# Reordering of the first two half-image steps: residual loads, Z splits, low-part subtractions moved from GpSimd to VectorE, and pooling ahead

A Trainium2 kernel in raw Bass, reviewed for correctness before it was run.

## The reference

~~~python
import numpy as np
import jax
import jax.numpy as jnp
def _softmax(x, axis=-1):
    return jax.nn.softmax(x, axis=axis)
def _gelu(x):
    return jax.nn.gelu(x, approximate=True)
def _silu(x):
    return jax.nn.silu(x)
def _sigmoid(x):
    return jax.nn.sigmoid(x)
def _layernorm(x, axis=-1, eps=1e-5):
    m = jnp.mean(x, axis=axis, keepdims=True)
    v = jnp.var(x, axis=axis, keepdims=True)
    return (x - m) / jnp.sqrt(v + eps)
def _scatter_add(tgt, idx, src, axis=0):
    return tgt.at[idx].add(src)
def _segment_sum(src, seg, n):
    return jax.ops.segment_sum(src, seg, n)
kernel_name = 'mk_conv_seq_d1_conv_nchw1024_6e6e71'
def setup_inputs(seed: int = 0):
    np.random.seed(seed)
    _w = jnp.asarray
    def _rec_inputs():
        import jax
        import jax.numpy as jnp
        _gk = jax.random.key(seed)
        x = -0.000125 + 0.9999 * jax.random.normal(jax.random.fold_in(_gk, 1), (32, 1024, 32, 32), jnp.float32)
        return x
    x = _rec_inputs()
    def _L0_conv_setup():
        import jax, jax.numpy as jnp
        import numpy as np
        HPLANES = 256
        def _maxpool2(x):
            B, C, H, W = x.shape
            return x.reshape(B, C, H // 2, 2, W // 2, 2).max(axis=(3, 5))
        key = jax.random.key(seed)
        ks = jax.random.split(key, 5)
        B, C, H, W = (32, 1024, 32, 32)
        hp = HPLANES
        std = 0.01
        return {'x': jax.random.normal(ks[0], (B, C, H, W), jnp.float32), 'theta_w': jax.random.normal(ks[1], (hp, C), jnp.float32) * std, 'theta_b': jnp.zeros((hp,), jnp.float32), 'phi_w': jax.random.normal(ks[2], (hp, C), jnp.float32) * std, 'phi_b': jnp.zeros((hp,), jnp.float32), 'g_w': jax.random.normal(ks[3], (hp, C), jnp.float32) * std, 'g_b': jnp.zeros((hp,), jnp.float32), 'z_w': jax.random.normal(ks[4], (C, hp), jnp.float32) * std, 'z_b': jnp.zeros((C,), jnp.float32)}
    _L0_conv_all = _L0_conv_setup()
    _L0_conv_in = {k: v for k, v in _L0_conv_all.items() if k in ('theta_w', 'theta_b', 'phi_w', 'phi_b', 'g_w', 'g_b', 'z_w', 'z_b', )}
    del _L0_conv_all
    return {
        "x": x,
        "L0_conv_theta_w": _L0_conv_in["theta_w"],
        "L0_conv_theta_b": _L0_conv_in["theta_b"],
        "L0_conv_phi_w": _L0_conv_in["phi_w"],
        "L0_conv_phi_b": _L0_conv_in["phi_b"],
        "L0_conv_g_w": _L0_conv_in["g_w"],
        "L0_conv_g_b": _L0_conv_in["g_b"],
        "L0_conv_z_w": _L0_conv_in["z_w"],
        "L0_conv_z_b": _L0_conv_in["z_b"],
    }
def reference(x, L0_conv_theta_w, L0_conv_theta_b, L0_conv_phi_w, L0_conv_phi_b, L0_conv_g_w, L0_conv_g_b, L0_conv_z_w, L0_conv_z_b):
    import jax
    import jax.numpy as jnp
    def _L0_conv_ref(x, theta_w, theta_b, phi_w, phi_b, g_w, g_b, z_w, z_b):
        import jax, jax.numpy as jnp
        import numpy as np
        HPLANES = 256
        def _maxpool2(x):
            B, C, H, W = x.shape
            return x.reshape(B, C, H // 2, 2, W // 2, 2).max(axis=(3, 5))
        B, C, H, W = x.shape
        hp = theta_w.shape[0]
        q = jnp.einsum('bchw,dc->bdhw', x, theta_w) + theta_b[None, :, None, None]
        q = q.reshape(B, hp, H * W)
        xpool = _maxpool2(x)
        k = jnp.einsum('bchw,dc->bdhw', xpool, phi_w) + phi_b[None, :, None, None]
        k = k.reshape(B, hp, -1)
        v = jnp.einsum('bchw,dc->bdhw', xpool, g_w) + g_b[None, :, None, None]
        v = v.reshape(B, hp, -1)
        qk = jnp.einsum('bdn,bdm->bnm', q, k) * hp ** (-0.5)
        p = jax.nn.softmax(qk, axis=-1)
        vp = jnp.einsum('bdm,bnm->bdn', v, p)
        vp = vp.reshape(B, hp, H, W)
        out = jnp.einsum('bdhw,cd->bchw', vp, z_w) + z_b[None, :, None, None]
        return out + x
    def _gn(v, G=32, eps=1e-5):
        B_, C_, H_, W_ = v.shape
        g = v.reshape(B_, G, C_ // G, H_, W_)
        m = jnp.mean(g, axis=(2, 3, 4), keepdims=True)
        s = jnp.var(g, axis=(2, 3, 4), keepdims=True)
        return ((g - m) / jnp.sqrt(s + eps)).reshape(v.shape)
    def _ln_c(v, eps=1e-6):
        m = jnp.mean(v, axis=1, keepdims=True)
        s = jnp.var(v, axis=1, keepdims=True)
        return (v - m) / jnp.sqrt(s + eps)
    def _ln_t(v, eps=1e-5):
        m = jnp.mean(v, axis=-1, keepdims=True)
        s = jnp.var(v, axis=-1, keepdims=True)
        return (v - m) / jnp.sqrt(s + eps)
    def _to_tokens(v):
        B_, C_, H_, W_ = v.shape
        return v.reshape(B_, C_, H_ * W_).transpose(0, 2, 1)
    def _from_tokens(t, like):
        B_, C_, H_, W_ = like.shape
        return t.transpose(0, 2, 1).reshape(B_, C_, H_, W_)
    x = _L0_conv_ref(x, L0_conv_theta_w, L0_conv_theta_b, L0_conv_phi_w, L0_conv_phi_b, L0_conv_g_w, L0_conv_g_b, L0_conv_z_w, L0_conv_z_b)
    return x
_drawn_inputs = setup_inputs
def setup_inputs(seed=0):
    import zlib
    import numpy as np
    out = dict(_drawn_inputs(seed))
    spreads = {'L0_conv_theta_b': (0.0, 0.8),
     'L0_conv_phi_b': (0.0, 0.8),
     'L0_conv_g_b': (0.0, 0.467),
     'L0_conv_z_b': (0.0, 0.1)}
    factors = {'L0_conv_theta_w': 8.0, 'L0_conv_phi_w': 8.0}
    for name, (base, spread) in spreads.items():
        noise = np.random.default_rng([zlib.crc32(name.encode()), seed]).standard_normal(out[name].shape)
        drawn = base * np.exp(spread * noise) if base else spread * noise
        out[name] = jnp.asarray(drawn.astype(out[name].dtype))
    for name, factor in factors.items():
        out[name] = (out[name] * factor).astype(out[name].dtype)
    return out
~~~

## The kernel before

This version passed the check below.

Parts that the change does not touch are left out, as marked.

~~~python
import concourse.bass as bass
from concourse import mybir
from contextlib import ExitStack
P = 128
Q = 32
IMAGES = 32
C = 1024
D = 256
SIDE = 32
N = SIDE * SIDE
M = N // 4
KT = C // P
DT = D // P
MT = M // P
H = N // 2
MH = M // 2
NT = H // P
HALVES = 2 * IMAGES
PERIOD = 2
FIRST = 2
TAIL = 4
TURNS = (HALVES - FIRST - TAIL) // PERIOD
CH = 4
KC = KT // CH
XB = 4
XS = 4
SCALE = float(D) ** -0.5
PIECES = 4
WP = KT * D // PIECES
THETA, PHI, G = range(3)
TH_B, PH_B, G_B, Z_B = 0, DT, 2 * DT, 3 * DT
NB = 3 * DT + KT
HI, LO = 0, 1
PRODUCTS = ((HI, HI), (HI, LO), (LO, HI))
HB = H // 2
TB = KT // 2
# ... lines 37 to 39 left out
SPLITS = ((B11, T3), (T1, T4 + 1), (T3, T1))
P1, P2, P6, P5, P7, P3, P4 = range(7)
A_TOP, U_TOP, C11, V_BOT, C22, C12, C21 = range(7)
SUMS = 14
STILL = 192
def non_local_block(nc, x, theta_wt, phi_wt, g_wt, z_wt, biases, out):
    f32 = mybir.dt.float32
    f32r = mybir.dt.float32r
    ALU = mybir.AluOpType
    ACT = mybir.ActivationFunctionType
    AX = mybir.AxisListType
# ... lines 51 to 54 left out
    with ExitStack() as ctx:
        def sb(name, shape, dt):
            return ctx.enter_context(nc.sbuf_tensor(name, shape, dt))
        def sem(name):
            return ctx.enter_context(nc.semaphore(name))
# ... lines 60 to 87 left out
        bank = [ctx.enter_context(nc.psum_tensor(f"bank{i}", [P, 512], f32)) for i in range(8)]
# ... lines 89 to 160 left out
        def exists(turn, s, ahead):
            return not isinstance(turn, int) or PERIOD * turn + s + ahead < HALVES
        def begun(turn, s, least):
            return not isinstance(turn, int) or PERIOD * turn + s >= least
        def upto(turn, s, each, more):
# ... lines 166 to 178 left out
        def _(sp):
            def load_x(turn, s, c):
                if begun(turn, s, 1):
                    if isinstance(turn, int):
                        sp.wait_ge(pooled_done, upto(turn, s, CH, c + 1 - XB))
                    sp.wait_ge(x_ready, upto(turn, s, CH, c + 1 - XB))
                sp.dma_start(x_chunk(s, c)[:, :, :], x_v[image_of(turn, s), s % 2, :, c * KC:(c + 1) * KC, :]).then_inc(
                    x_loaded[(CH * s + c) % XB], 16)
            def load_weights(i, p):
                sp.dma_start(staged(i, p).rearrange("p (k d) -> p k d", d=D), weights_dram[i][p]).then_inc(w_loaded[i][p], 16)
            def load_top(turn, s):
                if begun(turn, s, 2):
                    sp.wait_ge(top_stored[s % 2], turn * (PERIOD // 2 * 32) + 32 * (s // 2))
                else:
                    sp.wait_ge(w_ready, ((THETA, G)[s] + 1) * PIECES)
                for j in (1, 0):
                    sp.dma_start(x_top[s % 2][:, 2 * j:2 * j + 2, :], x_v[image_of(turn, s), s % 2, :, 2 * j:2 * j + 2, :]).then_inc(
                        top_loaded[s % 2][j], 16)
            def load_bot(turn, s):
                for j in range(2):
                    if begun(turn, s, 1):
                        sp.wait_ge(bot_stored[j], upto(turn, s, 16, 0))
                    else:
                        sp.wait_ge(z_ready, 7)
                    sp.dma_start(x_bot[:, 2 * j:2 * j + 2, :], x_v[image_of(turn, s), s % 2, :, TB + 2 * j:TB + 2 * j + 2, :]).then_inc(
                        bot_loaded[j], 16)
            def store_top(turn, s):
                for j in range(2):
                    sp.wait_ge(o_added, upto(turn, s, SUMS, 2 * C12 + j + 1))
                    sp.dma_start(out_v[image_of(turn, s), s % 2, :, 2 * j:2 * j + 2, :], x_top[s % 2][:, 2 * j:2 * j + 2, :]).then_inc(
                        top_stored[s % 2], 16)
            def store_bot(turn, s):
                for j in range(2):
                    sp.wait_ge(o_added, upto(turn, s, SUMS, 2 * C21 + j + 1))
                    sp.dma_start(out_v[image_of(turn, s), s % 2, :, TB + 2 * j:TB + 2 * j + 2, :], x_bot[:, 2 * j:2 * j + 2, :]).then_inc(
                        bot_stored[j], 16)
            load_weights(THETA, 0)
# ... lines 216 to 219 left out
                load_x(0, 0, c)
            for p in range(PIECES):
                load_weights(PHI, p)
            for c in range(CH):
                load_x(0, 1, c)
            for p in range(PIECES):
                load_weights(G, p)
            for p in range(PIECES):
                sp.dma_start(x_bot[:, p, :], z_dram[p // 2, p % 2]).then_inc(z_loaded[p], 16)
            for c in range(CH):
                load_x(0, 2, c)
            def step(turn, s):
                load_top(turn, s)
                if begun(turn, s, 1):
                    load_bot(turn, s - 1)
                if exists(turn, s, 3):
                    for c in range(CH - 1):
                        load_x(turn, s + 3, c)
                if begun(turn, s, 1):
                    store_top(turn, s - 1)
                if exists(turn, s, 3):
                    load_x(turn, s + 3, CH - 1)
                if begun(turn, s, 1):
                    store_bot(turn, s - 1)
            steps(sp, step)
            last = FIRST + TAIL - 1
            load_bot(TURNS, last)
            store_top(TURNS, last)
            store_bot(TURNS, last)
            for j in range(2):
                sp.wait_ge(top_stored[j], IMAGES * 32)
                sp.wait_ge(bot_stored[j], HALVES * 16)
        @block.scalar
        def _(act):
            act.dma_start(bias[:, :], biases).then_inc(bias_loaded, 16)
            def hi_weights(i, p):
                act.wait_ge(w_loaded[i][p], 16)
                nc.scalar.activation(piece(i, p, HI), staged(i, p), ACT.Copy,
                                     scale=SCALE if i == PHI else 1.0).then_inc(w_hi, 1)
            def hi_x(turn, s, c):
                act.wait_ge(x_loaded[(CH * s + c) % XB], chunk_loads(turn, s, c))
                if begun(turn, s, 1) or c >= XS:
                    act.wait_ge(x_used, upto(turn, s, CH, c + 1 - XS))
                nc.scalar.activation(flat(x_split(s, c)[HI]), flat(x_chunk(s, c)), ACT.Copy).then_inc(x_hi, 1)
            def hi_pooled(turn, s, source):
                act.wait_ge(pooled_done, upto(turn, s, CH, CH))
                nc.scalar.activation(xp[HI][:, :, (s % 2) * MH:(s % 2 + 1) * MH], source, ACT.Copy).then_inc(xp_hi, 1)
            def hi_q(turn, s):
                for m in range(DT):
                    if m < DT - 1:
                        act.wait_ge(q_done, upto(turn, s, DT - 1, m + 1))
                    else:
                        act.wait_ge(x_used, upto(turn, s, CH, CH))
                    nc.scalar.activation(q[HI][:, m, :], q_banks(turn, s)[m][:, :], ACT.Identity,
                                         bias=bias[:, TH_B + m:TH_B + m + 1]).then_inc(q_hi, 1)
            def hi_k(image):
                act.wait_ge(k_done, image + 1)
                for m in range(DT):
                    nc.scalar.activation(k[HI][:, m, :], k_bank[:, m * M:(m + 1) * M], ACT.Identity,
                                         bias=phi_bias[:, m:m + 1]).then_inc(k_hi, 1)
            def hi_v(image):
                act.wait_ge(v_done, image + 1)
                nc.scalar.activation(flat(vt[HI]), v_bank[:, :], ACT.Copy).then_inc(v_hi, 1)
            def copy_att(turn, s):
                for m in range(DT):
                    act.wait_ge(a_done, upto(turn, s, DT, m + 1))
                    nc.scalar.activation(att_f[:, m:m + 3:2, :], a_bank[m][:, :].rearrange("p (j n) -> p j n", n=HB), ACT.Identity,
                                         bias=bias[:, G_B + m:G_B + m + 1]).then_inc(att_copied, 1)
            def hi_att(turn, s, group):
                if group:
                    act.wait_ge(t_done, upto(turn, s, 4, 2 + group))
                else:
                    act.wait_ge(att_copied, upto(turn, s, DT, DT))
                a, b = SPLITS[group]
                nc.scalar.activation(att[HI][:, a:b, :], att_f[:, a:b, :], ACT.Copy).then_inc(att_hi, 1)
            def add_bias(tile, i):
                return nc.scalar.activation(tile, tile, ACT.Identity, bias=bias[:, Z_B + i:Z_B + i + 1])
            def bias_top(turn, s):
                for j in range(2):
                    act.wait_ge(top_loaded[s % 2][j], turn * (PERIOD // 2 * 16) + 16 * (s // 2 + 1))
                    for i in (2 * j, 2 * j + 1):
                        last = add_bias(x_top[s % 2][:, i, :], i)
                    last.then_inc(top_ready, 1)
            def bias_bot(turn, s):
                for j in range(2):
                    act.wait_ge(bot_loaded[j], upto(turn, s, 16, 16))
                    for i in (2 * j, 2 * j + 1):
                        last = add_bias(x_bot[:, i, :], TB + i)
                    last.then_inc(bot_ready, 1)
            def hi_z(i, source, scale=1.0):
                nc.scalar.activation(zw[HI][:, i, :], source, ACT.Copy, scale=scale).then_inc(z_hi, 1)
            hi_weights(THETA, 0)
            hi_x(0, 0, 0)
# ... lines 313 to 320 left out
            hi_x(0, 1, 1)
            act.wait_ge(bias_loaded, 16)
            hi_q(0, 0)
            hi_x(0, 1, 2)
            hi_pooled(0, 1, pt_raw[:, :, :].rearrange("p a (b n) -> p (a b) n", n=MH))
            hi_x(0, 1, 3)
            for p in range(PIECES):
                hi_weights(G, p)
            for i, p in ((A11, 0), (A12, 1), (A22N, 3)):
                act.wait_ge(z_loaded[p], 16)
                hi_z(i, x_bot[:, p, :], -1.0 if i == A22N else 1.0)
            hi_x(0, 2, 0)
            for n, i in enumerate((S1, S3)):
                act.wait_ge(z_sum, n + 1)
                hi_z(i, z_sums(n))
            act.wait_ge(phi_bias_ready, 1)
            hi_k(0)
            for n, i in ((2, S2), (3, S4)):
                act.wait_ge(z_sum, n + 1)
                hi_z(i, z_sums(n))
            hi_x(0, 2, 1)
            def exps(turn, s):
                for i in range(NT):
                    if i % 2 == 0:
                        act.wait_ge(max_ready, upto(turn, s, 2, i // 2 + 1))
                    nc.scalar.activation(probs[:, i, :], s_bank[i // 2][:, (i % 2) * M:(i % 2 + 1) * M], ACT.Exp,
                                         bias=negmax[:, i:i + 1], accum_out=rowsum[:, i:i + 1]).then_inc(exp_done, 1)
            def normalize(turn, s):
                act.wait_ge(inv_done, upto(turn, s, 1, 1))
                for i in range(NT):
                    nc.scalar.activation(probs[:, i, :], probs[:, i, :], ACT.Copy, scale=rowinv[:, i:i + 1]).then_inc(p_ready, 1)
            def hi_pt(turn, s):
                act.wait_ge(pt_raw_done, upto(turn, s, P // Q, P // Q))
                nc.scalar.activation(flat(pt[HI]), flat(pt_raw), ACT.Copy).then_inc(pt_hi, 1)
            def step_first(turn, s):
                exps(turn, s)
                normalize(turn, s)
                hi_v(image_of(turn, s))
                hi_x(turn, s + 2, 2)
                hi_q(turn, s + 1)
                bias_top(turn, s)
                hi_pt(turn, s)
                hi_x(turn, s + 2, 3)
                exps(turn, s + 1)
                act.wait_ge(z_ready, 7)
                copy_att(turn, s)
                hi_att(turn, s, 0)
                normalize(turn, s + 1)
                hi_att(turn, s, 1)
                hi_att(turn, s, 2)
                hi_pooled(turn, s + 2, pooled[:, :, :])
            def step_even(turn, s):
                more, next_x = exists(turn, s, 1), exists(turn, s, 2)
                exps(turn, s)
                normalize(turn, s)
                hi_v(image_of(turn, s))
                hi_att(turn, s - 1, 1)
                hi_att(turn, s - 1, 2)
                if next_x:
                    hi_x(turn, s + 2, 0)
                bias_bot(turn, s - 1)
                if next_x:
                    hi_x(turn, s + 2, 1)
# ... lines 384 to 393 left out
                hi_att(turn, s, 0)
            def step_odd(turn, s):
                more, next_x = exists(turn, s, 1), exists(turn, s, 2)
                if begun(turn, s, 2):
                    exps(turn, s)
                    hi_att(turn, s - 1, 1)
                    normalize(turn, s)
                    hi_att(turn, s - 1, 2)
                if next_x:
                    hi_x(turn, s + 2, 0)
                if next_x:
                    hi_x(turn, s + 2, 1)
                bias_bot(turn, s - 1)
                if next_x:
                    hi_pooled(turn, s + 2, pooled[:, :, :])
                    hi_x(turn, s + 2, 2)
                bias_top(turn, s)
                if more:
                    hi_q(turn, s + 1)
                if next_x:
                    hi_x(turn, s + 2, 3)
                hi_pt(turn, s)
                if more:
                    hi_k(image_of(turn, s, 1))
                copy_att(turn, s)
# ... lines 419 to 430 left out
        def _(pool):
            def lo_x(turn, s, c):
                pool.wait_ge(x_hi, upto(turn, s, CH, c + 1))
                if begun(turn, s, 3):
                    pool.wait_ge(pooled_done, upto(turn, s, CH, c + 1))
                hi, lo = x_split(s, c)
                nc.gpsimd.tensor_tensor(flat(lo), flat(x_chunk(s, c)), raw(flat(hi)), ALU.subtract).then_inc(x_ready, 1)
            def lo_pooled(turn, s):
                ms = slice((s % 2) * MH, (s % 2 + 1) * MH)
                pool.wait_ge(xp_hi, upto(turn, s, 1, 1))
                nc.gpsimd.tensor_tensor(xp[LO][:, :, ms], pooled[:, :, :], raw(xp[HI][:, :, ms]),
                                        ALU.subtract).then_inc(xp_ready, 1)
            def lo_pt(turn, s):
                pool.wait_ge(pt_hi, upto(turn, s, 1, 1))
                nc.gpsimd.tensor_tensor(flat(pt[LO]), flat(pt_raw), raw(flat(pt[HI])), ALU.subtract).then_inc(pt_ready, 1)
            def difference(t, a, b):
                nc.gpsimd.tensor_tensor(att_f[:, t, :], att_f[:, a, :], att_f[:, b, :], ALU.subtract).then_inc(t_done, 1)
            def lo_att(turn, s, group):
                a, b = SPLITS[group]
                pool.wait_ge(att_hi, upto(turn, s, 3, group + 1))
                nc.gpsimd.tensor_tensor(att[LO][:, a:b, :], att_f[:, a:b, :], raw(att[HI][:, a:b, :]),
                                        ALU.subtract).then_inc(att_ready, 1)
            def blocks(turn, s):
                pool.wait_ge(att_copied, upto(turn, s, DT, DT))
                difference(T1, B12, B11)
                pool.wait_ge(t_done, upto(turn, s, 4, 1))
                difference(T2, B22, T1)
                lo_att(turn, s, 0)
                pool.wait_ge(t_done, upto(turn, s, 4, 2))
                difference(T4, T2, B21)
                difference(T3, B22, B12)
            pool.wait_ge(x_ready, 1)
            for c in range(1, CH):
                lo_x(0, 0, c)
            lo_x(0, 1, 0)
            lo_x(0, 1, 1)
            pool.wait_ge(xp_ready, 2)
            lo_x(0, 1, 2)
            lo_x(0, 1, 3)
            lo_x(0, 2, 0)
            lo_x(0, 2, 1)
            def step_first(turn, s):
                lo_x(turn, s + 2, 2)
                lo_pt(turn, s)
                lo_x(turn, s + 2, 3)
                blocks(turn, s)
                lo_att(turn, s, 1)
                lo_att(turn, s, 2)
                lo_pooled(turn, s + 2)
            def step(turn, s):
                if not begun(turn, s, 1):
                    return step_first(turn, s)
                next_x = exists(turn, s, 2)
                if begun(turn, s, 2):
                    lo_att(turn, s - 1, 1)
                    lo_att(turn, s - 1, 2)
                if next_x:
                    lo_x(turn, s + 2, 0)
                    lo_x(turn, s + 2, 1)
                    if s % 2:
                        lo_pooled(turn, s + 2)
# ... lines 492 to 504 left out
        def _(dve):
            def lo_weights(i, p):
                dve.wait_ge(w_hi, i * PIECES + p + 1)
                nc.vector.scalar_tensor_tensor(out=piece(i, p, LO), in0=staged(i, p),
                                               scalar=SCALE if i == PHI else 1.0, in1=raw(piece(i, p, HI)),
                                               op0=ALU.mult, op1=ALU.subtract).then_inc(w_ready, 1)
            def max_pool(turn, s, c, target):
                dve.wait_ge(x_loaded[(CH * s + c) % XB], chunk_loads(turn, s, c))
                squares = x_chunk(s, c)[:, :, :].rearrange("p k (r two w tow) -> p (k r) w two tow", two=2, tow=2, w=SIDE // 2)
                nc.vector.tensor_reduce(flat(target)[:, c * KC * MH:(c + 1) * KC * MH].rearrange("p (r w) -> p r w", w=SIDE // 2),
                                        squares, AX.XY, ALU.max).then_inc(pooled_done, 1)
            def lo_q(turn, s):
                for m in range(DT):
                    dve.wait_ge(q_hi, upto(turn, s, DT, m + 1))
                    nc.vector.scalar_tensor_tensor(out=q[LO][:, m, :], in0=q_banks(turn, s)[m][:, :],
                                                   scalar=bias[:, TH_B + m:TH_B + m + 1], in1=raw(q[HI][:, m, :]),
                                                   op0=ALU.add, op1=ALU.subtract).then_inc(q_ready, 1)
            def lo_k(image):
                dve.wait_ge(k_hi, image * DT + DT)
                for m in range(DT):
                    nc.vector.scalar_tensor_tensor(out=k[LO][:, m, :], in0=k_bank[:, m * M:(m + 1) * M],
                                                   scalar=phi_bias[:, m:m + 1], in1=raw(k[HI][:, m, :]),
                                                   op0=ALU.add, op1=ALU.subtract).then_inc(k_ready, 1)
            def lo_v(image):
                dve.wait_ge(v_hi, image + 1)
                nc.vector.tensor_tensor(flat(vt[LO]), v_bank[:, :], raw(flat(vt[HI])), ALU.subtract).then_inc(v_ready, 1)
            def transpose_probs(turn, s, b):
# ... lines 532 to 538 left out
            def add(turn, s, which):
                group, source, rows, cols = ((P1, o_x, 0, 0), (P6, o_x, 0, 1), (P2, o_y, 0, 0), (P5, o_v, 1, 1),
                                             (P7, o_x, 1, 1), (P3, o_v, 0, 1), (P4, o_x, 1, 0))[which]
                for j in range(2):
# ... lines 543 to 552 left out
                    nc.vector.tensor_tensor(tiles, source[j][:, :].rearrange("p (i n) -> p i n", n=HB), tiles,
                                            ALU.add).then_inc(o_added, 1)
            def sum_z():
                def z_block(p):
                    return x_bot[:, p, :]
                dve.wait_ge(w_ready, (PHI + 1) * PIECES)
                for p in range(PIECES):
                    dve.wait_ge(z_loaded[p], 16)
                nc.vector.tensor_tensor(z_sums(0), z_block(2), z_block(3), ALU.add).then_inc(z_sum, 1)
                nc.vector.tensor_tensor(z_sums(1), z_block(0), z_block(2), ALU.subtract).then_inc(z_sum, 1)
                dve.wait_ge(z_sum, 1)
                nc.vector.tensor_tensor(z_sums(2), z_sums(0), z_block(0), ALU.subtract).then_inc(z_sum, 1)
                dve.wait_ge(z_sum, 3)
                nc.vector.tensor_tensor(z_sums(3), z_block(1), z_sums(2), ALU.subtract).then_inc(z_sum, 1)
            def lo_z(order):
                sources = ((A11, x_bot[:, 0, :], 0), (A12, x_bot[:, 1, :], 1), (S2, z_sums(2), 5), (S1, z_sums(0), 3),
                           (S3, z_sums(1), 4), (S4, z_sums(3), 6), (A22N, x_bot[:, 3, :], 2))
                for n in order:
                    i, source, at = sources[n]
                    dve.wait_ge(z_hi, at + 1)
                    nc.vector.scalar_tensor_tensor(out=zw[LO][:, i, :], in0=source, scalar=-1.0 if i == A22N else 1.0,
                                                   in1=raw(zw[HI][:, i, :]), op0=ALU.mult, op1=ALU.subtract).then_inc(z_ready, 1)
            nc.vector.memset(still[:, :], 0.0).then_inc(still_ready, 1)
            dve.wait_ge(bias_loaded, 16)
            nc.vector.tensor_scalar(phi_bias[:, :], bias[:, PH_B:PH_B + DT], SCALE, None,
                                    ALU.mult).then_inc(phi_bias_ready, 1)
            lo_weights(THETA, 0)
            dve.wait_ge(x_hi, 1)
            nc.vector.tensor_tensor(flat(x_split(0, 0)[LO]), flat(x_chunk(0, 0)), raw(flat(x_split(0, 0)[HI])),
                                    ALU.subtract).then_inc(x_ready, 1)
            for p in range(1, PIECES):
                lo_weights(THETA, p)
# ... lines 585 to 588 left out
            for c in range(CH):
                max_pool(0, 1, c, pt_raw)
            for p in range(PIECES // 2, PIECES):
                lo_weights(PHI, p)
            dve.wait_ge(xp_hi, 1)
            nc.vector.tensor_tensor(xp[LO][:, :, :MH], pooled[:, :, :], raw(xp[HI][:, :, :MH]),
                                    ALU.subtract).then_inc(xp_ready, 1)
            dve.wait_ge(xp_hi, 2)
            nc.vector.tensor_tensor(xp[LO][:, :, MH:], pt_raw[:, :, :].rearrange("p a (b n) -> p (a b) n", n=MH),
                                    raw(xp[HI][:, :, MH:]), ALU.subtract).then_inc(xp_ready, 1)
            lo_q(0, 0)
            sum_z()
            for p in range(PIECES // 2):
                lo_weights(G, p)
            dve.wait_ge(phi_bias_ready, 1)
            lo_k(0)
            for p in range(PIECES // 2, PIECES):
                lo_weights(G, p)
            def max_scores(turn, s):
                for b in range(2):
                    dve.wait_ge(s_done, upto(turn, s, 2, b + 1))
                    nc.vector.tensor_reduce(negmax[:, 2 * b:2 * b + 2], s_bank[b][:, :].rearrange("p (i m) -> p i m", m=M),
                                            AX.X, ALU.max, negate=True).then_inc(max_ready, 1)
            def invert(turn, s):
                dve.wait_ge(exp_done, upto(turn, s, NT, NT))
                nc.vector.reciprocal(rowinv[:, :], rowsum[:, :]).then_inc(inv_done, 1)
            def pool_ahead(turn, s, c):
                if exists(turn, s, 2):
                    if c == 0:
                        dve.wait_ge(xp_ready, upto(turn, s, 1, 2))
                    max_pool(turn, s + 2, c, pooled)
            def step_first(turn, s):
                max_scores(turn, s)
                lo_z((0, 1, 2))
                invert(turn, s)
                lo_z((3, 4))
                transpose_probs(turn, s, 0)
                transpose_probs(turn, s, 1)
                lo_v(image_of(turn, s))
                lo_q(turn, s + 1)
                transpose_probs(turn, s, 2)
                transpose_probs(turn, s, 3)
                lo_z((5, 6))
                max_scores(turn, s + 1)
                for c in range(CH):
                    pool_ahead(turn, s, c)
                invert(turn, s + 1)
            def step_even(turn, s):
                max_scores(turn, s)
                pool_ahead(turn, s, 0)
                invert(turn, s)
                pool_ahead(turn, s, 1)
                lo_v(image_of(turn, s))
                transpose_probs(turn, s, 0)
                transpose_probs(turn, s, 1)
                add(turn, s - 1, A_TOP)
                transpose_probs(turn, s, 2)
                transpose_probs(turn, s, 3)
                add(turn, s - 1, U_TOP)
                add(turn, s - 1, C11)
# ... lines 649 to 655 left out
            def step_odd(turn, s):
                if begun(turn, s, 2):
                    max_scores(turn, s)
                    pool_ahead(turn, s, 0)
                    invert(turn, s)
                    pool_ahead(turn, s, 1)
                    add(turn, s - 1, A_TOP)
                    transpose_probs(turn, s, 0)
                    pool_ahead(turn, s, 2)
                    pool_ahead(turn, s, 3)
                    add(turn, s - 1, U_TOP)
                    transpose_probs(turn, s, 1)
                    add(turn, s - 1, C11)
                    add(turn, s - 1, V_BOT)
                else:
                    dve.wait_ge(pt_ready, 1)
                    transpose_probs(turn, s, 0)
                    add(turn, s - 1, A_TOP)
                    transpose_probs(turn, s, 1)
                    add(turn, s - 1, U_TOP)
                    add(turn, s - 1, C11)
                    pool_ahead(turn, s, 0)
                    pool_ahead(turn, s, 1)
                    add(turn, s - 1, V_BOT)
                    pool_ahead(turn, s, 2)
                    pool_ahead(turn, s, 3)
                transpose_probs(turn, s, 2)
                add(turn, s - 1, C22)
                transpose_probs(turn, s, 3)
                add(turn, s - 1, C12)
                if exists(turn, s, 1):
                    lo_q(turn, s + 1)
                add(turn, s - 1, C21)
                if exists(turn, s, 1):
                    lo_k(image_of(turn, s, 1))
            def step(turn, s):
                if not begun(turn, s, 1):
                    step_first(turn, s)
                else:
                    (step_even, step_odd)[s % 2](turn, s)
# ... lines 696 to 700 left out
        def _(pe):
            def product(dst, stationary, moving, start, stop, reopens=False):
# ... lines 703 to 705 left out
                return last
            def keep_busy(dst, times):
                for _ in range(times):
                    nc.tensor.matmul(dst[:, :STILL], still[:, :P], still[:, :], start=True, stop=True)
            def project_q(turn, s, c):
                if not exists(turn, s, 0):
                    return
                pe.wait_ge(x_ready, upto(turn, s, CH, c + 1))
                for m in range(DT):
                    for i in range(KC):
# ... lines 716 to 735 left out
            def scores(turn, s):
                pe.wait_ge(k_ready, image_of(turn, s, 1) * DT)
                pe.wait_ge(q_ready, upto(turn, s, DT, DT))
                for i in range(NT):
                    for m in range(DT):
# ... lines 741 to 745 left out
            def attend(turn, s):
                pe.wait_ge(v_ready, image_of(turn, s, 1))
                pe.wait_ge(pt_ready, upto(turn, s, 1, 1))
                for m in range(DT):
                    if begun(turn, s, 1):
                        pe.wait_ge(o_added, upto(turn, s - 1, SUMS, 2 * C12 + m + 1))
                    for h in range(2):
                        for mt in range(MT):
                            last = product(a_bank[m][:, h * HB:(h + 1) * HB], lambda a: vt[a][:, mt, m * P:(m + 1) * P],
                                           lambda b: pt[b][:, mt, h * HB:(h + 1) * HB], mt == 0, mt == MT - 1)
                    last.then_inc(a_done, 1)
            def project_out(turn, s, group):
                if not begun(turn, s, 0):
                    return
                zi, bi, banks, opens = ((A11, B11, o_x, True), (A12, B21, o_y, True), (S2, T2, o_x, False),
                                        (S1, T1, o_v, True), (S3, T3, o_x, False), (S4, B22, o_v, False),
                                        (A22N, T4, o_x, False))[group]
                reads = (None, None, A_TOP, None, U_TOP, V_BOT, C22)[group]
                if not begun(turn, s, 1):
                    pe.wait_ge(z_ready, group + 1)
                if group == P1:
                    pe.wait_ge(att_ready, upto(turn, s, 3, 1))
                elif group == P6:
                    pe.wait_ge(att_ready, upto(turn, s, 3, 2))
                elif group == P7:
                    pe.wait_ge(att_ready, upto(turn, s, 3, 3))
                for j in range(2):
                    if reads is not None:
                        pe.wait_ge(o_added, upto(turn, s, SUMS, 2 * reads + j + 1))
                    for i in (2 * j, 2 * j + 1):
                        last = product(banks[j][:, (i % 2) * HB:(i % 2 + 1) * HB], lambda a: zw[a][:, zi, i * P:(i + 1) * P],
                                       lambda b: att[b][:, bi, :], opens and i % 2 == 0, True, True)
                    last.then_inc(o_done, 1)
            pe.wait_ge(still_ready, 1)
            keep_busy(o_x[1], 52)
            for c in range(CH):
                pe.wait_ge(w_ready, THETA * PIECES + c + 1)
                project_q(0, 0, c)
            project_q(0, 1, 0)
            project_q(0, 1, 1)
            pe.wait_ge(w_ready, (PHI + 1) * PIECES)
            pe.wait_ge(xp_ready, 2)
            project_k()
            project_q(0, 1, 2)
            def step_first(turn, s):
                scores(turn, s)
                pe.wait_ge(w_ready, (G + 1) * PIECES)
                project_v()
                project_q(turn, s + 1, 3)
                project_q(turn, s + 2, 0)
                pe.wait_ge(exp_done, upto(turn, s, NT, NT))
                scores(turn, s + 1)
                project_q(turn, s + 2, 1)
                attend(turn, s)
            def step(turn, s):
# ... lines 801 to 803 left out
                if not second:
                    scores(turn, s)
                    pe.wait_ge(o_added, upto(turn, s - 1, SUMS, 0))
                if s % 2 == 0:
                    project_v()
                project_q(turn, s + 1, 2 if second else 0)
                if s % 2 == 0:
                    pe.wait_ge(v_ready, image_of(turn, s, 1))
                project_out(turn, s - 1, P1)
                if not second:
                    project_q(turn, s + 1, 1)
                pe.wait_ge(exp_done, upto(turn, s, NT, NT))
                project_out(turn, s - 1, P2)
                if second:
                    keep_busy(a_bank[0], 12)
                project_out(turn, s - 1, P6)
                project_q(turn, s + 1, 3 if second else 2)
                project_out(turn, s - 1, P5)
                project_out(turn, s - 1, P7)
                if not second:
                    project_q(turn, s + 1, 3)
                ending = not exists(turn, s, 1)
                if ending:
                    keep_busy(q_bank[0], 18)
                project_out(turn, s - 1, P3)
                if ending:
                    keep_busy(q_bank[0], 6)
                project_out(turn, s - 1, P4)
                if ending:
                    keep_busy(q_bank[0], 28)
                if s % 2 and exists(turn, s, 1):
                    pe.wait_ge(xp_ready, upto(turn, s, 1, 3))
                    pe.wait_ge(o_added, upto(turn, s - 1, SUMS, 2 * C11 + 1))
                    project_k()
                attend(turn, s)
            steps(pe, step)
            last = FIRST + TAIL - 1
            keep_busy(q_bank[0], 36)
            pe.wait_ge(o_added, upto(TURNS, last, SUMS, 0))
            for group in range(7):
                project_out(TURNS, last, group)
def kernel(x, L0_conv_theta_w, L0_conv_theta_b, L0_conv_phi_w, L0_conv_phi_b, L0_conv_g_w, L0_conv_g_b,
# ... lines 846 to 863 left out
    args = [nc.dram_tensor(name, a.shape, f32, kind="ExternalInput").ap() for name, a in arrays.items()]
    out = nc.dram_tensor("out", (IMAGES, C, N), f32, kind="ExternalOutput").ap()
# ... lines 866 to 869 left out
~~~

## The change

The change shortens the start-up of the non-local block, before the steady loop takes over. The second residual buffer is loaded and biased a step earlier, as soon as the Z blocks staged in it are consumed. VectorE takes over the first `pt`, `att` and `xp` low-part subtractions from GpSimd, and GpSimd is held back by waits while VectorE is on the critical path. Pooling for the next halves starts earlier, and a real `project_q` chunk replaces the dummy matmuls on TensorE.

~~~diff
--- before.py
+++ after.py
@@ -198,9 +198,9 @@
                 for j in range(2):
                     if begun(turn, s, 1):
                         sp.wait_ge(bot_stored[j], upto(turn, s, 16, 0))
                     else:
-                        sp.wait_ge(z_ready, 7)
+                        sp.wait_ge(z_ready, 3)
                     sp.dma_start(x_bot[:, 2 * j:2 * j + 2, :], x_v[image_of(turn, s), s % 2, :, TB + 2 * j:TB + 2 * j + 2, :]).then_inc(
                         bot_loaded[j], 16)
             def store_top(turn, s):
                 for j in range(2):
@@ -228,11 +228,12 @@
                 sp.dma_start(x_bot[:, p, :], z_dram[p // 2, p % 2]).then_inc(z_loaded[p], 16)
             for c in range(CH):
                 load_x(0, 2, c)
             def step(turn, s):
+                if not begun(turn, s, 2):
+                    return step_begun(turn, s)
                 load_top(turn, s)
-                if begun(turn, s, 1):
-                    load_bot(turn, s - 1)
+                load_bot(turn, s - 1)
                 if exists(turn, s, 3):
                     for c in range(CH - 1):
                         load_x(turn, s + 3, c)
                 if begun(turn, s, 1):
@@ -240,8 +241,21 @@
                 if exists(turn, s, 3):
                     load_x(turn, s + 3, CH - 1)
                 if begun(turn, s, 1):
                     store_bot(turn, s - 1)
+            def step_begun(turn, s):
+                if s == 0:
+                    load_top(turn, 0)
+                    load_bot(turn, 0)
+                for c in range(CH - 1):
+                    load_x(turn, s + 3, c)
+                if s:
+                    store_top(turn, s - 1)
+                load_x(turn, s + 3, CH - 1)
+                if s:
+                    store_bot(turn, s - 1)
+                else:
+                    load_top(turn, 1)
             steps(sp, step)
             last = FIRST + TAIL - 1
             load_bot(TURNS, last)
             store_top(TURNS, last)
@@ -329,16 +343,13 @@
             for i, p in ((A11, 0), (A12, 1), (A22N, 3)):
                 act.wait_ge(z_loaded[p], 16)
                 hi_z(i, x_bot[:, p, :], -1.0 if i == A22N else 1.0)
             hi_x(0, 2, 0)
-            for n, i in enumerate((S1, S3)):
+            for n, i in enumerate((S1, S3, S2, S4)):
                 act.wait_ge(z_sum, n + 1)
                 hi_z(i, z_sums(n))
             act.wait_ge(phi_bias_ready, 1)
             hi_k(0)
-            for n, i in ((2, S2), (3, S4)):
-                act.wait_ge(z_sum, n + 1)
-                hi_z(i, z_sums(n))
             hi_x(0, 2, 1)
             def exps(turn, s):
                 for i in range(NT):
                     if i % 2 == 0:
@@ -364,12 +375,13 @@
                 exps(turn, s + 1)
                 act.wait_ge(z_ready, 7)
                 copy_att(turn, s)
                 hi_att(turn, s, 0)
+                hi_pooled(turn, s + 2, pooled[:, :, :])
                 normalize(turn, s + 1)
                 hi_att(turn, s, 1)
                 hi_att(turn, s, 2)
-                hi_pooled(turn, s + 2, pooled[:, :, :])
+                bias_bot(turn, s)
             def step_even(turn, s):
                 more, next_x = exists(turn, s, 1), exists(turn, s, 2)
                 exps(turn, s)
                 normalize(turn, s)
@@ -402,9 +414,10 @@
                 if next_x:
                     hi_x(turn, s + 2, 0)
                 if next_x:
                     hi_x(turn, s + 2, 1)
-                bias_bot(turn, s - 1)
+                if begun(turn, s, 2):
+                    bias_bot(turn, s - 1)
                 if next_x:
                     hi_pooled(turn, s + 2, pooled[:, :, :])
                     hi_x(turn, s + 2, 2)
                 bias_top(turn, s)
@@ -454,9 +467,12 @@
                 pool.wait_ge(att_copied, upto(turn, s, DT, DT))
                 difference(T1, B12, B11)
                 pool.wait_ge(t_done, upto(turn, s, 4, 1))
                 difference(T2, B22, T1)
-                lo_att(turn, s, 0)
+                if begun(turn, s, 1):
+                    lo_att(turn, s, 0)
+                else:
+                    pool.wait_ge(att_ready, 1)
                 pool.wait_ge(t_done, upto(turn, s, 4, 2))
                 difference(T4, T2, B21)
                 difference(T3, B22, B12)
             pool.wait_ge(x_ready, 1)
@@ -465,19 +481,20 @@
             lo_x(0, 1, 0)
             lo_x(0, 1, 1)
             pool.wait_ge(xp_ready, 2)
             lo_x(0, 1, 2)
+            pool.wait_ge(z_ready, 3)
             lo_x(0, 1, 3)
+            pool.wait_ge(z_ready, 7)
             lo_x(0, 2, 0)
             lo_x(0, 2, 1)
             def step_first(turn, s):
                 lo_x(turn, s + 2, 2)
-                lo_pt(turn, s)
+                pool.wait_ge(pt_ready, 1)
                 lo_x(turn, s + 2, 3)
                 blocks(turn, s)
                 lo_att(turn, s, 1)
                 lo_att(turn, s, 2)
-                lo_pooled(turn, s + 2)
             def step(turn, s):
                 if not begun(turn, s, 1):
                     return step_first(turn, s)
                 next_x = exists(turn, s, 2)
@@ -597,14 +614,13 @@
             nc.vector.tensor_tensor(xp[LO][:, :, MH:], pt_raw[:, :, :].rearrange("p a (b n) -> p (a b) n", n=MH),
                                     raw(xp[HI][:, :, MH:]), ALU.subtract).then_inc(xp_ready, 1)
             lo_q(0, 0)
             sum_z()
-            for p in range(PIECES // 2):
+            for p in range(PIECES):
                 lo_weights(G, p)
             dve.wait_ge(phi_bias_ready, 1)
             lo_k(0)
-            for p in range(PIECES // 2, PIECES):
-                lo_weights(G, p)
+            lo_z((0, 1, 6))
             def max_scores(turn, s):
                 for b in range(2):
                     dve.wait_ge(s_done, upto(turn, s, 2, b + 1))
                     nc.vector.tensor_reduce(negmax[:, 2 * b:2 * b + 2], s_bank[b][:, :].rearrange("p (i m) -> p i m", m=M),
@@ -618,22 +634,32 @@
                         dve.wait_ge(xp_ready, upto(turn, s, 1, 2))
                     max_pool(turn, s + 2, c, pooled)
             def step_first(turn, s):
                 max_scores(turn, s)
-                lo_z((0, 1, 2))
+                lo_z((2, 3))
                 invert(turn, s)
-                lo_z((3, 4))
+                lo_z((4, 5))
+                pool_ahead(turn, s, 0)
                 transpose_probs(turn, s, 0)
                 transpose_probs(turn, s, 1)
                 lo_v(image_of(turn, s))
                 lo_q(turn, s + 1)
                 transpose_probs(turn, s, 2)
                 transpose_probs(turn, s, 3)
-                lo_z((5, 6))
                 max_scores(turn, s + 1)
-                for c in range(CH):
+                dve.wait_ge(pt_hi, 1)
+                nc.vector.tensor_tensor(flat(pt[LO]), flat(pt_raw), raw(flat(pt[HI])), ALU.subtract).then_inc(pt_ready, 1)
+                for c in range(1, CH):
                     pool_ahead(turn, s, c)
                 invert(turn, s + 1)
+                dve.wait_ge(att_hi, 1)
+                a, b = SPLITS[0]
+                nc.vector.tensor_tensor(att[LO][:, a:b, :], att_f[:, a:b, :], raw(att[HI][:, a:b, :]),
+                                        ALU.subtract).then_inc(att_ready, 1)
+                dve.wait_ge(xp_hi, 3)
+                nc.vector.tensor_tensor(xp[LO][:, :, :MH], pooled[:, :, :], raw(xp[HI][:, :, :MH]),
+                                        ALU.subtract).then_inc(xp_ready, 1)
+                pool_ahead(turn, s + 1, 0)
             def step_even(turn, s):
                 max_scores(turn, s)
                 pool_ahead(turn, s, 0)
                 invert(turn, s)
@@ -667,21 +693,22 @@
                     transpose_probs(turn, s, 1)
                     add(turn, s - 1, C11)
                     add(turn, s - 1, V_BOT)
                 else:
-                    dve.wait_ge(pt_ready, 1)
                     transpose_probs(turn, s, 0)
                     add(turn, s - 1, A_TOP)
+                    pool_ahead(turn, s, 1)
+                    pool_ahead(turn, s, 2)
+                    add(turn, s - 1, U_TOP)
+                    pool_ahead(turn, s, 3)
+                    add(turn, s - 1, C11)
+                    add(turn, s - 1, V_BOT)
+                    add(turn, s - 1, C22)
                     transpose_probs(turn, s, 1)
-                    add(turn, s - 1, U_TOP)
-                    add(turn, s - 1, C11)
-                    pool_ahead(turn, s, 0)
-                    pool_ahead(turn, s, 1)
-                    add(turn, s - 1, V_BOT)
-                    pool_ahead(turn, s, 2)
-                    pool_ahead(turn, s, 3)
-                transpose_probs(turn, s, 2)
-                add(turn, s - 1, C22)
+                    transpose_probs(turn, s, 2)
+                if begun(turn, s, 2):
+                    transpose_probs(turn, s, 2)
+                    add(turn, s - 1, C22)
                 transpose_probs(turn, s, 3)
                 add(turn, s - 1, C12)
                 if exists(turn, s, 1):
                     lo_q(turn, s + 1)
@@ -760,10 +787,10 @@
                 zi, bi, banks, opens = ((A11, B11, o_x, True), (A12, B21, o_y, True), (S2, T2, o_x, False),
                                         (S1, T1, o_v, True), (S3, T3, o_x, False), (S4, B22, o_v, False),
                                         (A22N, T4, o_x, False))[group]
                 reads = (None, None, A_TOP, None, U_TOP, V_BOT, C22)[group]
-                if not begun(turn, s, 1):
-                    pe.wait_ge(z_ready, group + 1)
+                if not begun(turn, s, 1) and group == P1:
+                    pe.wait_ge(z_ready, 7)
                 if group == P1:
                     pe.wait_ge(att_ready, upto(turn, s, 3, 1))
                 elif group == P6:
                     pe.wait_ge(att_ready, upto(turn, s, 3, 2))
@@ -814,11 +841,12 @@
                     project_q(turn, s + 1, 1)
                 pe.wait_ge(exp_done, upto(turn, s, NT, NT))
                 project_out(turn, s - 1, P2)
                 if second:
-                    keep_busy(a_bank[0], 12)
+                    project_q(turn, s + 1, 3)
                 project_out(turn, s - 1, P6)
-                project_q(turn, s + 1, 3 if second else 2)
+                if not second:
+                    project_q(turn, s + 1, 2)
                 project_out(turn, s - 1, P5)
                 project_out(turn, s - 1, P7)
                 if not second:
                     project_q(turn, s + 1, 3)
~~~

## The check

The check is the build for the chip, then a run in the instruction-level simulator with its race detector on. The run must end, and the outputs must be finite and agree with the reference within bounds. The ways it can end:

A. it passes
B. a data race: two accesses to the same memory (SBUF, PSUM or DRAM) that nothing orders, a PSUM bank conflict among them
C. a semaphore race: a wait that different increments can meet, or an increment or clear that is not ordered with a wait and can change what the wait sees
D. deadlock or hang: instructions wait on each other for ever, whether the build finds the cycle, the simulator stops, or the run times out
E. NaN or inf turns up in an output or on the way
F. wrong values: finite, but they differ from the reference by more than the check allows
G. a read of memory that was never written or still holds another tile's data, or an access out of bounds
H. the build refuses the kernel: no space, an operand or instruction that the hardware rules do not allow, or a check of the builder such as low-precision accumulation
I. the chip stops the program with an error

## The review, before the run

The steady loop and the tail keep their order. The new branches fall on `begun(turn, s, 2)` or `begun(turn, s, 1)`, so only steps (0,0) and (0,1) and the prologue need tracing.

**`x_bot` reuse after `z_ready >= 3` (was 7).** This place deserves the least trust.
- The readers of the Z blocks are ACT `hi_z` for A11, A12 and A22N (`z_hi` 1 to 3), DVE `sum_z`, and DVE `lo_z`.
- `lo_z((0, 1, 6))` takes exactly the three `x_bot` sources, with `at` 0, 1 and 2, so `z_ready` 3 follows all three ACT reads.
- `sum_z` runs earlier on DVE. It is also ordered through ACT: S4 waits `z_sum` 4 before `hi_k(0)`, and `lo_k(0)` waits `k_hi` before `lo_z`.
- The remaining four `lo_z` read `z_sums`, not `x_bot`. They appear to live in `att_f`, which `copy_att` overwrites only after `act.wait_ge(z_ready, 7)`.

**Z order.** ACT now emits A11, A12, A22N, S1, S3, S2, S4. The `at` values 0, 1, 2, 3, 4, 5, 6 still match. PE waits `z_ready` 7 once at P1, which covers the permuted completion order.

**Semaphores with two incrementing engines.**
- `pt_ready`: DVE makes 1, and Pool waits for 1 before its own `lo_pt(0,1)` makes 2.
- `att_ready`: DVE makes 1, and Pool waits for 1 in `blocks` before making 2 and 3.
- `xp_ready`: DVE makes 3. Pool's 4 needs `xp_hi` 4, which needs `pooled_done` 16, from max-pools that DVE issues after its own wait for `xp_ready` 3.

**DVE hazards on its own data.**
- The `pt[LO]` subtract reads `pt_raw` after `pt_hi` 1, which follows `pt_raw_done` 4.
- The removed `dve.wait_ge(pt_ready, 1)` is covered. DVE does the read itself, and its `att_hi` 1 wait follows `attend(0,0)`, which waits `pt_ready`.
- `xp[LO]` reads `pooled` after `xp_hi` 3, which follows `pooled_done` 12. `pool_ahead(0,1,0)` then waits `xp_ready` 3 before overwriting `pooled`.
- The old `xp` half 0 was last read by `project_v` of image 0; `hi_v` and `lo_v` come after `v_done`.
- The `att` split 0 covers the blocks B11 and B21. Pool meanwhile writes only T blocks.

**Deadlock.**
- Pool's `z_ready` 3 wait delays `lo_x(0,1,3)`. SP needs that for `load_x(0,2,3)`, but `z_ready` 3 needs no SP load later than `load_x(0,2,0)`, issued earlier (`x_ready` 5).
- Pool's `z_ready` 7 wait precedes `lo_x(0,2,0)`. DVE reaches 7 after `invert(0,0)`, which needs `scores(0,0)` and `hi_x(0,2,1)` (`x_used` 6), nothing later from Pool.
- DVE's `pt_hi` wait comes after `max_scores(0,1)`. PE runs `scores(0,1)` before `attend(0,0)`, so there is no cycle.
- DVE's `att_hi` 1 follows `exps(0,1)` and `copy_att`; ACT's `hi_pooled(0,2)` needs `pooled_done` 12, made before that wait.
- `pool_ahead(0,1,0)` needs `load_x(0,3,0)`: `pooled_done` 9 and `x_ready` 9, both already made.
- In step (0,1), C22 now precedes transposes 1 and 2. It needs P7, hence `att_ready` 3 and U_TOP, neither of which needs those transposes.

**Counts.** Adds keep the order A, U, C11, V, C22, C12, C21, so the `o_added` thresholds hold. `pool_ahead(0,1,·)` runs once per chunk. `bias_bot(0,0)` runs once, since `step_odd` now guards it. Chunks 2 and 3 of `project_q(0,2)` each run once.

**PSUM.** `project_q(0,2,3)` moves ahead of P6. It accumulates in the banks that chunk 2 already used. Dropping `keep_busy(a_bank[0], 12)` is harmless because P5 opens its bank with start.

**Numerics and build.** The arithmetic is the same. The VectorE subtract forms already appear for `xp` and `vt`. No new buffer is allocated.

What remains is the left-out code: the waits inside `add` and `transpose_probs`, parts of `project_q`, and the bank aliases.

A 88%, B 5%, C 2%, D 3%, E 0.3%, F 1%, G 0.3%, H 0.3%, I 0.1%

Forecast: A

## The result

The version passed the check. It also gave the right result on a Trainium2 chip.

## Which parts matter

Each of these was run through the same check:

- the change without its part at lines 202 to 244 (from `sp.wait_ge(z_ready, 7)`) of the kernel before: passed the check
- the change without its part at lines 469 to 479 (from `lo_x(0, 1, 3)`) of the kernel before: failed with a data race ("RaceCondition: Single-core race (core 0) / WRITE(pt_lo) without proper synchronization with prior op WRITE(pt_lo) which is DVE instruction #66, but this WRITE is only synchronized with DVE instructions through #63. / Prior Instruction I-1359 : DVE TensorTensor wait:S[pt_hi]>=1 out=[dt.float32r@pt_lo_set:[[1024, 128], [1, 1024]]] in=[dt.float32@pt_raw_set:[[1024, 128], [1, 1024]], dt.float32@pt_hi_set:[[1024, 128], [1, 1024]]] op=AluOpType.subtract  update:S[pt_ready]++1")
- the change without its part at lines 631 to 820 (from `lo_z((5, 6))`) of the kernel before: failed with a data race ("RaceCondition: Single-core race (core 0) / WRITE(z_lo) without proper synchronization with prior op WRITE(z_lo) which is DVE instruction #43, but this WRITE is only synchronized with DVE instructions through #41. / Prior Instruction I-1326 : DVE TensorScalarPtr wait:S[z_hi]>=7 out=[dt.float32r@z_lo_set+1024:[[3584, 128], [1, 512]]] in=[dt.float32@att_f_set+1536:[[2048, 128], [1, 512]], 1, dt.float32@z_hi_set+1024:[[3584, 128], [1, 512]]] op0=AluOpType.mult reverse0=False op1=AluOpType.subtract reverse1=False apply_transpose=False is_tensor_scalar_addr=Fa")

## Why

**Low-part subtractions moved to VectorE.**
- In step (0,0), VectorE now makes the first writes of `pt[LO]` and `att[LO]` and the third of `xp[LO]`. GpSimd makes the following ones.
- Two lines order the two writers of the first two: `pool.wait_ge(pt_ready, 1)` in GpSimd's `step_first` and `pool.wait_ge(att_ready, 1)` in `blocks`. They order both the increments and the data.
- The run without lines 469 to 479 puts `lo_pt(0,0)` and `lo_pooled(0,2)` back on GpSimd while VectorE still does the same work, and it drops the two `z_ready` waits. It fails with two unordered writes of `pt_lo`.
- The message says the later write is synchronized only through DVE #63, while VectorE's own write is #66. GpSimd's `lo_pt` waits only for `pt_hi`, which follows the last `transpose_probs`. The two reductions of `max_scores(0,1)` stand between those transposes and the subtract, so #63 fits the last transpose.

**The `xp` hand-over.**
- VectorE's third `xp_ready` follows `dve.wait_ge(xp_hi, 3)`.
- GpSimd's fourth waits for `xp_hi` 4, which needs `pooled_done` 16. Those pools begin with `pool_ahead(0,1,0)`, which waits for `xp_ready` 3. This orders the increments, and it also stops `pooled` being overwritten before it is read.

**Each Z low part is written once.**
- The groups `(0, 1, 6)`, `(2, 3)` and `(4, 5)` name all seven once.
- The run without lines 631 to 820 keeps those groups and restores `lo_z((5, 6))`. It fails on a second write of `z_lo`. The prior writer waits for `z_hi` 7 and reads `att_f` at offset 1536, so it is S4.
- In-order issue on one engine did not count as ordering there. The sync bound #41 fits `invert(0,0)`, since `lo_z((4, 5))` gives #42 and #43 and the ScalarE work that VectorE then waits for before the restored call (`hi_v`, `hi_q`) follows `normalize(0,0)`, which waits for `inv_done`.
- That run also restored a duplicate `pool_ahead` of chunk 0 and removed increments that GpSimd waits for. The race came first and hid whatever those would do.

**Early reuse of `x_bot`.**
- `sp.wait_ge(z_ready, 3)` is enough only because the first three `lo_z` are the three that read `x_bot`. ScalarE's reads are covered by `z_hi` 1 to 3.
- `sum_z` precedes them on VectorE. `lo_k(0)` also waits for `hi_k(0)`, which follows ScalarE's wait for `z_sum` 4.
- With the old order `(0, 1, 2)`, a count of 3 would have meant A11, A12 and S2. The load could then overwrite block 3 before A22N's low part read it (not run).
- The run that restores lines 202 to 244 passed, so the early load is optional. The full version shows that the threshold of 3 also holds.

**`z_sums` in `att_f`.** The printed operand `att_f_set+1536` confirms the sharing. ScalarE's `act.wait_ge(z_ready, 7)` before `copy_att` protects the sums.

**TensorE's Z wait.** The old `group + 1` counts no longer match the new order: at 3 the finished block is A22N, while P6 uses S2. The single wait for 7 is correct. It may be redundant, because P1 also waits for `att_ready` 1, which VectorE raises after all seven (not run).

**No circular wait.** GpSimd's wait for `z_ready` 7 stands before `lo_x(0,2,0)`. VectorE's last `lo_z` needs `scores(0,0)` and `exps(0,0)`. The latter follows `hi_x(0,2,1)`, which needs `x_used` 6. Nothing there waits for that `lo_x`.

The runs do not settle whether GpSimd's two `z_ready` waits matter for correctness. No dependency found in the printed code needs them. The body of `transpose_probs`, parts of `add` and `project_q`, and the bank assignments are not visible. The runs do not isolate the moved `project_q` chunk or the dropped `keep_busy`.

## On a chip

Nothing is open as to whether this version can run correctly on hardware: the stated result is that it gave the right result on a Trainium2 chip. That result does not say how many runs were made. The Trainium skill's VectorE page warns that issue order on one engine does not make data visible to the next instruction, so the semaphore waits remain the ground for safety across timings.

## The review in hindsight

The forecast was right. The deciding step was the section "Semaphores with two incrementing engines", which found the GpSimd waits that hand `pt_ready` and `att_ready` over from VectorE. The run without the GpSimd part failed exactly there.

That section spoke only of increments, though. The failure was a race on the data: both engines wrote `pt[LO]` for the same half. `pool.wait_ge(pt_ready, 1)` also orders VectorE's write before GpSimd's next one, which the review did not say.

"Z order" checked the `at` values but did not state that each of the seven indices is named exactly once. The third run shows that a repeat can be a race even on one engine.

The place named as least trustworthy, `x_bot` after `z_ready` 3, was worked out correctly. The inference that `z_sums` live in `att_f` is confirmed by the printed operand. The new load order in `step_begun` was followed only for `load_x(0,3,0)`; `load_top(0,1)`, now at the end of step (0,0) but still straight after `load_x(0,3,3)`, was not mentioned; its `w_ready` wait is unchanged.

## What to carry to other kernels

When work moves from one engine to another for the first trips only, check that the old engine no longer does it and that its next write to the same buffer waits for the new engine's write; a wait for a shared input that was signalled before that write is not enough. When a list of one-time writes is regrouped, count that each index appears exactly once, because two writes from one engine can still be an unordered pair. When a wait's count is lowered, list which instructions that count now stands for in the new order.
